# A change to a kernel

A Trainium2 kernel in raw Bass. Each change is traced through the code before it is run; then its result is given, and at the end why.

## The inputs

From the reference program:

~~~python
kernel_name = 'mk_adaln_ffn_d2_seqx_r8_23f270'
~~~

The reference program's inputs, by name, type and shape:

~~~text
x: float32 [2, 512, 128]
cond_1024: float32 [2, 128]
mask_Bx1x1xS_ff0: float32 [2, 1, 1, 512]
L0_cond_c_attn_w: float32 [128, 384]
L0_cond_c_attn_b: float32 [384]
L0_cond_c_proj_w: float32 [128, 128]
L0_cond_c_proj_b: float32 [128]
L0_cond_uk_w: float32 [128, 128]
L0_cond_uk_b: float32 [128]
L0_cond_uv_w: float32 [128, 128]
L0_cond_uv_b: float32 [128]
L0_ffn_expert_tokens: float32 [8, 128]
L0_ffn_W1: float32 [8, 128, 512]
L0_ffn_b1: float32 [8, 512]
L0_ffn_W2: float32 [8, 512, 512]
L0_ffn_b2: float32 [8, 512]
L0_ffn_W3: float32 [8, 512, 128]
L0_ffn_b3: float32 [8, 128]
L1_cond_weight: float32 [1, 128, 128, 1]
L1_ffn_gate_w: float32 [128, 8]
L1_ffn_c_fc: float32 [8, 128, 512]
L1_ffn_fc_bias: float32 [8, 1, 512]
L1_ffn_c_proj: float32 [8, 512, 128]
L1_ffn_proj_bias: float32 [8, 1, 128]
~~~

## The kernel

This version passes the check below. Parts that the changes do not touch are left out, as marked.

~~~python
from contextlib import ExitStack
import concourse.bass as bass
from concourse import mybir
ALU = mybir.AluOpType
ACT = mybir.ActivationFunctionType
F32 = mybir.dt.float32
BF16 = mybir.dt.bfloat16
F16 = mybir.dt.float16
I32 = mybir.dt.int32
U32 = mybir.dt.uint32
AX_X = mybir.AxisListType.X
P = 128
B, S, D = 2, 512, 128
R = S // P
H, HD = 16, 8
# ... lines 16 to 18 left out
E = 8
HID = 512
HC = HID // P
# ... lines 22 to 29 left out
IMG = 32
SLOTS0 = B * S
NB = (2 * B * S + E * (P - 1)) // P
CAP = int(1.25 * B * S * 2 / E)
CT = -(-CAP // P)
LAST = CAP - (CT - 1) * P
CLEAR_ROWS = 16
N_CLEAR = E * SLOTS0 // P // CLEAR_ROWS + 2
IN_UP = 16.0
W_UP = 128.0
DOWN = 1.0 / (IN_UP * W_UP)
PRODUCTS = ((0, 0), (0, 1), (1, 0))
W_TILES = HC * HC + 2 * HC
W_EARLY = HC * HC + HC
W_RING = 4
LEAD, UNROLL = 3, 4
# ... lines 46 to 51 stand in the diff
N_ROWS = ROW_IMG + B
def score_units():
    out = []
    for kc in range(KC):
        heads = 1 if kc < 2 else kc if kc == 2 else 4
# ... lines 57 to 63 left out
def build(nc, x, cond, mask, attn_w, attn_b, proj_w, proj_b, uk_w, uk_b, uv_w, uv_b,
          et, W1, b1, W2, b2, W3, b3, l1w, gate_w, c_fc, fc_b, c_proj, pr_b, out):
    ctx = ExitStack()
    with ctx:
# ... lines 68 to 74 left out
        x0_d = dram("x0_slots", (E * SLOTS0, 2 * D + 2), F16)
        x1_d = dram("x1_slots", (DUMP1 + P, D + 1), F32)
        y0_d = dram("y0_rows", (FREE1, D), F32)
        y1_d = dram("y1_rows", (FREE1 + E * CT * P, D), F32)
        def sb(name, shape, dt=F32, stack=ctx):
            return stack.enter_context(nc.sbuf_tensor(name, shape, dt))
        w2_sb = [[sb(f"w2_sb{k}{q}", [P, E * HID], F16) for q in range(2)] for k in range(HC)]
        zeros = w2_sb[HC - 1][0]
        w1_sb = [[sb(f"w1_sb{m}{q}", [P, E * P], F16) for q in range(2)] for m in range(HC)]
        w_ring = [sb(f"w_ring{n}", [P, E, P]) for n in range(W_RING)]
        x_sb = sb("x_sb", [P, B, R, D])
        sent = sb("sent", [P, B, 2, R, D + 1])
        ident = sb("ident", [P, P])
        identh = sb("identh", [P, P], F16)
# ... lines 89 to 102 left out
        free_row = sb("free_row", [P, E, CT])
        is_free = sb("is_free", [P, CT])
        top_v = sb("top_v", [P, B, R, 8])
        top_i = sb("top_i", [P, B, R, 8], U32)
        top_f = sb("top_f", [P, B, R, 8])
        oh = sb("oh", [P, 2, B, R, E])
        ohsum = sb("ohsum", [P, B, R, E])
# ... lines 110 to 112 left out
        pick = sb("pick", [P, 2, B, R, E])
        slot_f = sb("slot_f", [P, 2, B, R])
        rank_f = sb("rank_f", [P, 2, B, R])
        keep = sb("keep", [P, 2, B, R])
        slot0 = sb("slot0", [P, 2, B, R], I32)
        slot1 = sb("slot1", [P, 2, B, R], I32)
# ... lines 119 to 124 stand in the diff
        ended = sb("ended", [1, NB, E])
        endblk = sb("endblk", [1, NB, E])
        tabf = sb("tabf", [1, 5, NB])
        tab = sb("tab", [1, 2, NB], I32)
        with ExitStack() as at:
            with ExitStack() as pre:
# ... lines 131 to 135 left out
                part = sb("part", [P, 2 * B, 3, IMG + S], BF16, pre)
# ... lines 137 to 174 left out
        w3_sb = [[sb(f"w3_sb{k}{q}", [P, E * P], F16) for q in range(2)] for k in range(HC)]
        b3_sb = sb("b3_sb", [P, E * D])
        fc_sb = sb("fc_sb", [P, E, HID])
        cp_sb = sb("cp_sb", [P, E, HC, D])
        prb_sb = sb("prb_sb", [P, E, D])
        back = sb("back", [P, 2, B, R, D])
        id_all = sb("id_all", [P, NB], I32)
        id_now = sb("id_now", [P, 2], I32)
        id1 = sb("id1", [P, 4, CT], I32)
        xcT = sb("xcT", [P, B, R, P])
        with ExitStack() as f0:
            xg = sb("xg", [P, 2, 2 * D + 2], F16, f0)
            xgT = sb("xgT", [P, 2, 2, P], F16, f0)
            h32 = sb("h32", [P, 2, HID], F32, f0)
            z32 = sb("z32", [P, HID], F32, f0)
            h1 = sb("h1", [P, 2, 2, HID], F16, f0)
            h2 = sb("h2", [P, 2, 2, HID], F16, f0)
            y_sb = sb("y_sb", [P, 2, D], F32, f0)
        tg = sb("tg", [P, 2, CT, D + 1])
        tgT = sb("tgT", [P, 2, 2, CAP], F16)
# ... lines 195 to 200 stand in the diff
        (x_in, rows_in, wqkv_in, uk_in, cond_in, mask_in, misc_in, b3_in, w_hi, w_lo, l1w_in,
         zero_out) = sems(
            "x_in rows_in wqkv_in uk_in cond_in mask_in misc_in b3_in w_hi w_lo l1w_in "
            "zero_out")
        w_in = [sem(f"w_in{n}") for n in range(W_RING)]
        pool_step, dve_step, act_step, ident_ready, consts, zeroed = sems(
            "pool_step dve_step act_step ident_ready consts zeroed")
        (xT_done, xT_ready, cols_done, cols_ready, img_done, img_ready, qkv_done, qkv_ready, hi_ready,
         mid_ready, parts_ready, v_done, v_ready, simg_done, simg_ready, vimg_done, vimg_ready,
         var_ready, sqrt_ready, wc_ready, wcT_done, wcT_ready, mask_ready, kbd_ready, vplace_ready) = sems(
# ... lines 211 to 215 left out
        a_done, a_used, m_parts, s_done, exp_done, pv_done, o_ready, cnt_ready, slot_ready, tab_ready = sems(
# ... lines 217 to 219 left out
        sent0, tx_done, xgT_ready, mm1_done, gelu1_done, h1_ready, mm2_done, gelu2_done, h2_ready, \
            mm3_done, y_ready = sems(
                "sent0 tx_done xgT_ready mm1_done gelu1_done h1_ready mm2_done gelu2_done h2_ready "
                "mm3_done y_ready")
        hi1_ready, hi2_ready, z_copied, tz_done = sems("hi1_ready hi2_ready z_copied tz_done")
        xg_in = [sem(f"xg_in{n}") for n in range(2)]
        y_out = [sem(f"y_out{n}") for n in range(2)]
        back_in = [sem(f"back_in{n}") for n in range(B)]
        x1_ready, xc_done, xc_ready, xcT_done, xcT_ready, lg_done, cnt1_ready, rank1_done, slot1_ready, dl_ready, \
            th_ready, sent1 = sems(
# ... lines 230 to 235 stand in the diff
        z_out = [sem(f"z_out{n}") for n in range(2)]
        back1_in = [sem(f"back1_in{n}") for n in range(B)]
        def stepper(eng, stepped):
            steps = 0
            def step(ins):
                nonlocal steps
                steps += 1
                ins.then_inc(stepped, 1)
                eng.wait_ge(stepped, steps)
# ... lines 245 to 253 left out
        def chunk_units(kc):
            return [k + 1 for k, u in enumerate(UNITS) if u[0] == kc]
        def b_pieces():
            out = [[] for _ in range(groups + 1)]
            for c in range(groups * KC + 1):
                n, kc = divmod(c, KC)
# ... lines 260 to 262 left out
                if c:
                    out[n] += [("pv", *divmod(c - 1, KC))]
# ... lines 265 to 270 left out
        def merged(one, two):
            at = sorted([(i / len(one), 0, p) for i, p in enumerate(one)]
                        + [((i + 0.5) / len(two), 1, p) for i, p in enumerate(two)], key=lambda q: q[:2])
# ... lines 274 to 283 left out
        a_at = {p: i for i, p in enumerate(a_order)}
        pair = [ctx.enter_context(nc.psum_tensor(f"pair{n}", [P, 2, 512], F32)) for n in range(2)]
        single = [ctx.enter_context(nc.psum_tensor(f"bank{n}", [P, 512], F32)) for n in range(4, 8)]
        def bank(n):
            return pair[n // 2][:, n % 2, :] if n < 4 else single[n - 4][:, :]
        FC_BANKS = (2, 3, 6, 7)
        XC_BANKS = ((0, 1), (4, 5))
# ... lines 291 to 296 left out
        def chunk_of(w):
            n, k = divmod(w, NU)
# ... lines 299 to 309 left out
        def w_tile(n):
            cols_of = lambda c: slice(c * P, (c + 1) * P)
            by_expert = lambda t, at: t[:, :].rearrange("p (e n) -> p e n", e=E)[:, :, at]
            if n < HC * HC:
                k, m = divmod(n, HC)
                return W2[:, cols_of(k), cols_of(m)], [by_expert(t, cols_of(m)) for t in w2_sb[k]]
            k = (n - HC * HC) % HC
# ... lines 317 to 324 left out
        def _(sp):
# ... lines 326 to 337 left out
            def store_parts(b):
                for i in range(2):
# ... lines 340 to 343 left out
                    for c, m in enumerate(which):
                        sp.dma_start(rows[c * HD:(c + 1) * HD].rearrange("d h t -> h d t"),
                                     part[:, n, m, 0:width]).then_inc(rows_out[n], 16)
# ... lines 347 to 364 left out
            def load_a(n):
                b, g = divmod(n, NG)
# ... lines 367 to 371 left out
            def load_b(n):
                b, g = divmod(n, NG)
# ... lines 374 to 416 left out
                    load_block(j, LEAD + n, first[n])
            first = table(mybir.EngineType.SP, 1, REST, NB - REST)
            for i in range(REST, NB):
                load_block(0, i, first[i - REST])
# ... lines 421 to 437 stand in the diff
            for b in range(B):
                sp.wait_ge(r_ready, R * (b + 1))
                sp.dma_start(out[b].rearrange("(p r) d -> p r d", r=R), x_sb[:, b]).then_inc(out_sent, 16)
            sp.wait_ge(out_sent, 16 * B)
        @block.gpsimd
        def _(pool):
            step = stepper(pool, pool_step)
            step(pool.memset(ident[:, :], 0.0))
            pool.affine_select(out=ident[:, :], in_=ident[:, :], compare_op=ALU.not_equal, fill=1.0, base=0,
                               pattern=[[-1, P]], channel_multiplier=1).then_inc(ident_ready, 1)
# ... lines 448 to 453 left out
            pool.affine_select(out=identb[:, :], in_=identb[:, :], compare_op=ALU.not_equal, fill=1.0,
                               base=0, pattern=[[-1, P]], channel_multiplier=1)
            pool.affine_select(out=identh[:, :], in_=identh[:, :], compare_op=ALU.not_equal, fill=1.0,
                               base=0, pattern=[[-1, P]], channel_multiplier=1)
            pool.affine_select(out=causal_a[:, :], in_=causal_a[:, :], compare_op=ALU.is_ge, fill=MASKED,
                               base=0, pattern=[[-1, P]], channel_multiplier=1)
            pool.affine_select(out=causal_b[:, :], in_=causal_b[:, :], compare_op=ALU.is_ge, fill=MASKED,
                               base=0, pattern=[[1, P]], channel_multiplier=-1)
            pool.affine_select(out=tri[:, :], in_=tri[:, :], compare_op=ALU.is_ge, fill=0.0, base=-1,
                               pattern=[[1, P]], channel_multiplier=-1)
            pool.memset(mrowone[:, :, 1:IMG], 0.0)
            step(pool.affine_select(out=hmask[:, :], in_=hmask[:, :], compare_op=ALU.is_ge, fill=0.0,
                                    base=0, pattern=[[-HD, H]], channel_multiplier=1))
            step(pool.affine_select(out=hmask[:, :], in_=hmask[:, :], compare_op=ALU.is_ge, fill=0.0,
                                    base=HD - 1, pattern=[[HD, H]], channel_multiplier=-1))
            pool.tensor_copy(hsel[:, :, 0], hmask[:, :])
            pool.affine_select(out=place[:, :, 0:HD], in_=place[:, :, 0:HD], compare_op=ALU.not_equal,
                               fill=1.0, base=0, pattern=[[-HD, H], [-1, HD]], channel_multiplier=1)
            at_one = onec[:, :, HD].rearrange("p (g j) -> p g j", j=G)
# ... lines 473 to 478 stand in the diff
            pool.iota(bidx[:, :, :], [[1, NB], [0, E]], base=0, channel_multiplier=0, **any_f)
            for b in range(B):
                for k in range(2):
                    pool.iota(sent[:, b, k].bitcast(I32)[:, :, D], [[1, R]], base=1 + (k * B + b) * S,
                              channel_multiplier=R)
            pool.iota(free_row[:, :, :], [[CT * P, E], [P, CT]], base=FREE1, channel_multiplier=1, **any_f)
            pool.iota(dump[:, :], [[0, 1]], base=DUMP1, channel_multiplier=1, **any_f).then_inc(consts, 1)
# ... lines 486 to 495 left out
            x1_clear = x1_d[0:DUMP1].rearrange("(p w) d -> p w d", p=P)
# ... lines 497 to 506 left out
            def dispatch(b, k, slots, dst, signal):
                for r in range(R):
                    row = sent[:, b, k, r, :]
                    pool.indirect_dma_start(
                        dst, bass.IndirectOffsetOnAxis(ap=slots[:, k, b, r:r + 1], axis=0),
                        row.bitcast(F16) if dst is x0_d else row, None).then_inc(signal, 16)
# ... lines 513 to 519 left out
            for i in range(NB):
                if i < E // 2:
                    two = slice(2 * i, 2 * i + 2)
                    pool.dma_start(fc_sb[:, two, :], c_fc[two].rearrange("e p n -> p e n")).then_inc(l1w_in, 16)
                    pool.dma_start(cp_sb[:, two], c_proj[two].rearrange("e (c p) n -> p e c n", p=P)
                                   ).then_inc(l1w_in, 16)
                if i == E // 2:
                    pool.dma_start(prb_sb[:, :, :].rearrange("p e d -> p (e d)"),
                                   pr_b.rearrange("e o d -> (e o d)").partition_broadcast(P)
                                   ).then_inc(l1w_in, 16)
                if i:
                    pool.wait_ge(y_out[(i - 1) % 2], 16 * ((i - 1) // 2 + 1))
                pool.wait_ge(y_ready, i + 1)
                pool.indirect_dma_start(
                    y0_d, bass.IndirectOffsetOnAxis(ap=id_now[:, i % 2:i % 2 + 1], axis=0),
                    y_sb[:, i % 2, :], None).then_inc(y_out[i % 2], 16)
            for n in range(2 * B):
                k, b = divmod(n, B)
                if n < 2:
                    pool.wait_ge(slot1_ready, n + 1)
# ... lines 540 to 545 stand in the diff
                        y1_d, bass.IndirectOffsetOnAxis(ap=id1[0:k, e % 4, c:c + 1], axis=0),
                        z_sb[0:k, e % 2, c, :], None).then_inc(z_out[e % 2], 16)
        @block.scalar
        def _(act):
            act.dma_start(wqkv[:, :], attn_w).then_inc(wqkv_in, 16)
# ... lines 551 to 561 left out
            for n in range(2 * B):
                b, i = divmod(n, 2)
# ... lines 564 to 566 left out
                act.copy(part[:, n, 0, 0:w], src).then_inc(hi_ready, 1)
                act.wait_ge(mid_ready, n + 1)
                act.copy(part[:, n, 1, 0:w], res[:, i, 0:w]).then_inc(act_step, 1)
            def high_part(n):
                act.wait_ge(w_in[n % W_RING], 16 * (n // W_RING + 1))
                if n == (HC - 1) * HC:
                    act.wait_ge(zero_out, 16 * N_CLEAR)
                act.activation(w_tile(n)[1][0], w_ring[n % W_RING][:, :, :], ACT.Copy, scale=W_UP
# ... lines 575 to 602 left out
            def hidden_units(i, e, got, to, bias_row, done):
                for c in range(HC):
                    ins = act.activation(to[:, c * P:(c + 1) * P], got[:, c * P:(c + 1) * P], ACT.Gelu,
                                         bias=cols[:, bass.ds(e * HC + (bias_row + c), 1)], scale=DOWN)
# ... lines 607 to 630 left out
                for n in range(UNROLL):
                    gelu1(j, LEAD + n + 2, of[n + 2])
                    gelu2(j, LEAD + n, of[n])
            of = table(mybir.EngineType.Activation, 0, REST, NB - REST)
            for i in range(REST, NB):
# ... lines 636 to 651 stand in the diff
                    if e and c % 2 == 0:
                        act.wait_ge(hT_ready, 2 * e - 1 + c // 2)
                    act.activation(h1_32[:, c, :], bank(FC_BANKS[c])[:, 0:CAP], ACT.Gelu,
                                   bias=cols[:, ROW_FC + e * HC + c:ROW_FC + e * HC + c + 1], scale=DOWN
                                   ).then_inc(hid_done, 1)
                    if c % 2:
                        act.wait_ge(hid_done, e * HC + c + 1)
                        if e >= 2:
                            act.wait_ge(z_done, e - 1)
                        act.activation(hT[:, e % 2, 0, c - 1:c + 1, :], h1_32[:, c - 1:c + 1, :], ACT.Copy,
                                       scale=IN_UP).then_inc(hT_hi, 1)
        @block.tensor
        def _(pe):
            mm, tr = pe.matmul, pe.transpose
# ... lines 666 to 678 left out
            mm(bank(4), wqkv[:, 0:D], xT[:, 0, :], start=True, stop=True).then_inc(qkv_done, 1)
            mm(bank(5), wqkv[:, D:2 * D], xT[:, 0, :], start=True, stop=True).then_inc(qkv_done, 1)
            pe.wait_ge(cols_ready, 1)
            mm(bank(3)[:, 0:B], ukT, cols[:, ROW_IMG:ROW_IMG + B], start=True, stop=True)
            mm(bank(3)[:, B:2 * B], uvT, cols[:, ROW_IMG:ROW_IMG + B], start=True, stop=True
               ).then_inc(img_done, 1)
            pe.wait_ge(xT_ready, 2)
            mm(bank(6), wqkv[:, 0:D], xT[:, 1, :], start=True, stop=True).then_inc(qkv_done, 1)
            mm(bank(7), wqkv[:, D:2 * D], xT[:, 1, :], start=True, stop=True).then_inc(qkv_done, 1)
            for b in range(B):
                for kc in range(KC):
                    ins = mm(bank(b)[:, kc * P:(kc + 1) * P], xT[:, b, kc * P:(kc + 1) * P],
# ... lines 691 to 693 left out
            for b in range(B):
                pe.wait_ge(vplace_ready, b + 1)
                for g in range(NG):
                    ins = mm(bank(3)[:, g * P:(g + 1) * P],
# ... lines 698 to 702 left out
            for b in range(B):
                pe.wait_ge(qkv_ready, 2 * b + 1)
                for t in range(KC):
                    at_c = (b * KC + t) * H
                    ins = mm(bank(2)[:, at_c:at_c + H], q32[:, b, t * P:(t + 1) * P], kimg_bd[:, b, :],
# ... lines 708 to 718 left out
            def score(n, t, hp):
                b, g = divmod(n, NG)
                pe.wait_ge(qka_in[n % 2], 32 * (n // 2 + 1))
                n_keys = (t + 1) * P
                for i in range(2):
                    j = 2 * hp + i
                    to = a_bank(("score", n, t, hp))[:, i, :]
                    mm(to[:, 0:n_keys], qa[:, n % 2, j, t * P:(t + 1) * P],
                       ka[:, n % 2, j, IMG:IMG + n_keys], start=True, stop=False)
                    ins = mm(to[:, t * P:n_keys], identb[:, :], causal_a[:, :], start=False, stop=True)
                return ins
            def second_scores(n, k):
                v = s_index(n, k)
                to = bank(4 + v % 3)
# ... lines 733 to 767 left out
            for piece in schedule:
# ... lines 769 to 777 left out
                to = a_bank(piece)[:, 0, :]
                if kind == "score":
                    ins = score(*arg)
                elif kind == "maxT":
                    pe.wait_ge(m_parts, arg[0] + 1)
                    to = to.bitcast(BF16)
# ... lines 784 to 821 left out
            def transpose_x(j, c):
# ... lines 823 to 826 left out
                to = bank(0).bitcast(F16)
# ... lines 828 to 840 left out
            def second_layer(j, c, e):
# ... lines 842 to 845 left out
                for k in range(HC):
                    for n, (wq, hq) in enumerate(PRODUCTS):
                        ins = mm(bank(3), h1[:, s, hq, k * P:(k + 1) * P], w2_sb[k][wq][:, bass.ds(e * HID, HID)],
                                 start=(k == 0 and n == 0), stop=(k == HC - 1 and n == len(PRODUCTS) - 1))
                ins.then_inc(mm2_done, 1)
            def transpose_z(j, c):
# ... lines 852 to 855 left out
                for m in range(HC):
                    ins = tr(bank(4)[:, m * P:(m + 1) * P], z32[:, m * P:(m + 1) * P], ident[:, :])
                ins.then_inc(tz_done, 1)
            def third_layer(j, c, e):
# ... lines 860 to 863 left out
                for k in range(HC):
                    for n, (wq, hq) in enumerate(PRODUCTS):
                        ins = mm(bank(5)[:, 0:D], h2[:, s, hq, k * P:(k + 1) * P],
                                 w3_sb[k][wq][:, bass.ds(e * P, P)], start=(k == 0 and n == 0),
                                 stop=(k == HC - 1 and n == len(PRODUCTS) - 1))
# ... lines 869 to 905 left out
            def logits(b):
                pe.wait_ge(xcT_ready, b + 1)
                for r in range(R):
                    ins = mm(bank(2 + b)[:, r * E:(r + 1) * E], xcT[:, b, r, :], gate_sb[:, :], start=True,
                             stop=True)
                ins.then_inc(lg_done, 1)
            for b in range(B):
                for r in range(R):
                    pe.wait_ge(x1_ready, b * R + r + 1)
                    ins = mm(bank(XC_BANKS[b][1])[:, r * D:(r + 1) * D], x_sb[:, b, r, :], wcT_sb[:, b, :],
                             start=True, stop=True)
                ins.then_inc(xcT_done, 1)
                for r in range(R):
                    ins = mm(bank(XC_BANKS[b][0])[:, r * D:(r + 1) * D], wcT_sb[:, b, :], x_sb[:, b, r, :],
                             start=True, stop=True)
                ins.then_inc(xc_done, 1)
                logits(b)
            c1 = cntb[:, :, :, :].rearrange("p k b e -> p (k b) e")
            for n in range(2 * B):
                if n < 2:
                    pe.wait_ge(cnt1_ready, n + 1)
                to = bank(6 if n == 0 else 7)[:, n * E:(n + 1) * E]
                ins = mm(to, tri[:, :], c1[:, n, :], start=True, stop=(n == 0))
                for before in range(n):
# ... lines 930 to 944 stand in the diff
                    if e:
                        pe.wait_ge(hid_done, n - HC + 1)
                    for i, (wq, xq) in enumerate(PRODUCTS):
                        ins = mm(bank(FC_BANKS[c])[:, 0:CAP], fc16[wq][:, e, c * P:(c + 1) * P],
                                 tgT[:, e % 2, xq, :], start=(i == 0), stop=(i == len(PRODUCTS) - 1))
                    ins.then_inc(fc_done, 1)
            def project(e):
                pe.wait_ge(hT_ready, (e + 1) * 2)
                if e >= 2:
                    pe.wait_ge(z_ready, e - 1)
                for t in range(CT):
                    k = P if t < CT - 1 else LAST
                    for c in range(HC):
                        for i, (wq, hq) in enumerate(PRODUCTS):
                            ins = mm(bank(4 + e % 2)[0:k, t * P:t * P + D],
# ... lines 960 to 970 stand in the diff
                    hidden(e + 1)
                project(e)
        @block.vector
        def _(dve):
            step = stepper(dve, dve_step)
            tt, ts, copy = dve.tensor_tensor, dve.tensor_scalar, dve.tensor_copy
# ... lines 977 to 979 left out
            for b in range(B):
                step(dve.scalar_tensor_tensor(out=wc_sb[:, b, :], in0=lw_sb, scalar=float(D) ** -0.5,
                                              in1=cond_bc[:, b, :], op0=ALU.mult, op1=ALU.mult))
                step(dve.tensor_tensor_reduce(out=sq_sb, in0=wc_sb[:, b, :], in1=wc_sb[:, b, :], scale=1.0,
                                              scalar=0.0, op0=ALU.mult, op1=ALU.add,
                                              accum_out=nrm[:, b, 0:1]))
            ts(nrm[:, :, 1], nrm[:, :, 0], 1e-8, None, ALU.add).then_inc(var_ready, 1)
            dve.wait_ge(mask_in, 16)
            step(copy(mpart[:, 0, :], mask_sb[:, :]))
            step(tt(mres[:, :], mask_sb[:, :], mpart[:, 0, :], ALU.subtract))
            step(copy(mpart[:, 1, :], mres[:, :]))
            tt(mpart[:, 2, :], mres[:, :], mpart[:, 1, :], ALU.subtract).then_inc(mask_ready, 1)
            for b in range(B):
                dve.wait_ge(xT_done, b + 1)
                copy(xT[:, b, :].rearrange("d (p r) -> d r p", r=R),
                     bank(b).rearrange("d (r p) -> d r p", r=R)).then_inc(xT_ready, 1)
            dve.wait_ge(cols_done, 1)
            copy(cols[:, :], bank(2)[:, 0:N_ROWS])
            copy(ukT, bank(2)[:, P:2 * P])
            copy(uvT, bank(2)[:, 2 * P:3 * P]).then_inc(cols_ready, 1)
            dve.wait_ge(cols_ready, 1)
            def qkv(n):
                b, i = divmod(n, 2)
                dve.wait_ge(qkv_done, n + 1)
                if i == 0:
                    ts(q32[:, b, :], bank(4 + n), cols[:, ROW_QKV:ROW_QKV + 1], SM_SCALE, ALU.add, ALU.mult
                       ).then_inc(qkv_ready, 1)
                else:
                    ts(k32[:, b, IMG:], bank(4 + n), cols[:, ROW_QKV + 1:ROW_QKV + 2], None, ALU.add
                       ).then_inc(qkv_ready, 1)
            def residue(n):
                b, i = divmod(n, 2)
# ... lines 1012 to 1014 left out
                tt(res[:, i, 0:w], src, part[:, n, 0, 0:w], ALU.subtract).then_inc(mid_ready, 1)
            def last_part(n):
                b, i = divmod(n, 2)
                w = IMG + S if i else S
                dve.wait_ge(act_step, n + 1)
                tt(part[:, n, 2, 0:w], res[:, i, 0:w], part[:, n, 1, 0:w], ALU.subtract
# ... lines 1021 to 1024 left out
            step(ts(vimg[:, :], bank(3)[:, B:2 * B], cols[:, ROW_UV:ROW_UV + 1], None, ALU.add))
            step(ts(k32[:, :, 0], bank(3)[:, 0:B], cols[:, ROW_UK:ROW_UK + 1], None, ALU.add))
# ... lines 1027 to 1029 left out
            for b in range(B):
                ins = ts(kimg_bd[:, b, :], hmask[:, :], k32[:, b, 0:1], None, ALU.mult)
# ... lines 1032 to 1034 left out
            ts(vplace, place, vimg[:, 0:1], None, ALU.mult).then_inc(vplace_ready, 1)
# ... lines 1036 to 1038 left out
            for b in range(B):
                dve.wait_ge(v_done, b + 1)
                tt(v_sb[:, b, :, :, 0:HD], bank(b).rearrange("p (k h d) -> p k h d", k=KC, h=H),
                   vb_bc[:, :].rearrange("p (o h d) -> p o h d", o=1, h=H).broadcast_to([P, KC, H, HD]),
                   ALU.add).then_inc(v_ready, 1)
            dve.wait_ge(vimg_done, 1)
            tt(vimg_bd[:, 0], bank(3).rearrange("p (h c) -> p h c", c=32), onec, ALU.add
               ).then_inc(vimg_ready, 1)
            ts(vplace, place, vimg[:, 1:2], None, ALU.mult).then_inc(vplace_ready, 1)
# ... lines 1048 to 1067 left out
            copy(wcT_sb[:, :, :].rearrange("p b i -> p (b i)"), bank(3)[:, 0:B * P]).then_inc(wcT_ready, 1)
            dve.wait_ge(simg_ready, 1)
            def low_part(n):
                dve.wait_ge(w_hi, n + 1)
                _, (hi, lo) = w_tile(n)
                dve.scalar_tensor_tensor(out=lo, in0=w_ring[n % W_RING][:, :, :], scalar=W_UP, in1=hi,
                                         op0=ALU.mult, op1=ALU.subtract).then_inc(w_lo, 1)
            def maxima(n, first, last):
# ... lines 1076 to 1081 left out
                for at_step in range(first, last):
# ... lines 1083 to 1092 left out
                    else:
                        tt(mp[:, :, 2, :], mr[:, :, :], mp[:, :, 1, :], ALU.subtract).then_inc(m_parts, 1)
# ... lines 1095 to 1106 left out
            for piece in schedule:
# ... lines 1108 to 1112 left out
                if kind == "pv":
                    n, kc = arg
                    if kc == KC - 1:
# ... lines 1116 to 1118 left out
                        copy(o_sb[:, n % O_RING, :], bank(7)).then_inc(o_ready, 1)
# ... lines 1120 to 1132 left out
                elif kind == "maxT":
# ... lines 1134 to 1136 left out
                    copy(mrow[:, n % 2, :], flat.bitcast(BF16)[0:3 * G, 0:S]).then_inc(a_used, 1)
# ... lines 1138 to 1145 left out
                elif kind == "onT":
                    b, r = arg
                    copy(onT[:, r, :], flat[:, 0:P]).then_inc(a_used, 1)
                elif kind == "aT":
                    b, = arg
                    ts(aT[:, :, :].rearrange("p r q -> p (r q)"), flat, cols[:, ROW_PROJ:ROW_PROJ + 1], None,
                       ALU.add).then_inc(a_used, 1)
# ... lines 1153 to 1162 left out
                elif kind == "route":
                    b, = arg
                    copy(lg[:, b].rearrange("p r e -> p (r e)"), flat[:, 0:R * E]).then_inc(a_used, 1)
# ... lines 1166 to 1170 left out
                    copy(cntb[:, 0, b, :], cnt[:, 0, b, :]).then_inc(cnt_ready, 1)
                elif kind == "count":
                    b, = arg
                    tt(rank[:, 0, b, 0, :], flat[:, 0:E], base0[:, :], ALU.add).then_inc(a_used, 1)
# ... lines 1175 to 1181 left out
                    copy(slot0[:, :, b, :], slot_f[:, :, b, :]).then_inc(slot_ready, 1)
                else:
# ... lines 1184 to 1198 left out
                    step(ts(tabf[:, 3, :], tabf[:, 2, :], float(P), None, ALU.mult))
                    step(dve.scalar_tensor_tensor(out=tabf[:, 4, :], in0=tabf[:, 0, :], scalar=float(SLOTS0),
                                                  in1=tabf[:, 3, :], op0=ALU.mult, op1=ALU.add))
                    ts(tab[:, 0, :], tabf[:, 0, :], float(E - 1), None, ALU.min)
                    ts(tab[:, 1, :], tabf[:, 4, :], float(E * SLOTS0 - P), None, ALU.min
                       ).then_inc(tab_ready, 1)
            def copy_x(j, c):
# ... lines 1206 to 1209 left out
                copy(id_all[:, bass.ds(i, 1)], xg[:, s, 2 * D:].bitcast(I32))
                copy(xgT[:, s].rearrange("p q n -> p (q n)"), bank(0).bitcast(F16)[:, 0:2 * P]
                     ).then_inc(xgT_ready, 1)
            def copy_z(j, c):
# ... lines 1214 to 1217 left out
                copy(z32[:, :], bank(3)).then_inc(z_copied, 1)
            def split_1(j, c):
# ... lines 1220 to 1223 left out
                ts(h1[:, s, 0, :], h32[:, 0], IN_UP, None, ALU.mult).then_inc(hi1_ready, 1)
                dve.wait_ge(hi1_ready, i + 1)
                dve.scalar_tensor_tensor(out=h1[:, s, 1, :], in0=h32[:, 0], scalar=IN_UP, in1=h1[:, s, 0, :],
                                         op0=ALU.mult, op1=ALU.subtract).then_inc(h1_ready, 1)
            def split_2(j, c):
# ... lines 1229 to 1232 left out
                ts(h2[:, s, 0, :], h32[:, 1], IN_UP, None, ALU.mult).then_inc(hi2_ready, 1)
                dve.wait_ge(hi2_ready, i + 1)
                dve.scalar_tensor_tensor(out=h2[:, s, 1, :], in0=h32[:, 1], scalar=IN_UP, in1=h2[:, s, 0, :],
                                         op0=ALU.mult, op1=ALU.subtract).then_inc(h2_ready, 1)
            def result(j, c, e):
# ... lines 1238 to 1242 left out
                copy(id_now[:, s:s + 1], id_all[:, bass.ds(i, 1)])
                dve.scalar_tensor_tensor(out=y_sb[:, s, :], in0=bank(5)[:, 0:D], scalar=DOWN,
                                         in1=b3_sb[:, bass.ds(e * D, D)], op0=ALU.mult, op1=ALU.add
# ... lines 1246 to 1272 left out
            for i in range(REST, NB):
                copy_z(0, i)
                if i + 3 < NB:
                    copy_x(0, i + 3)
                if i + 2 < NB:
                    split_1(0, i + 2)
# ... lines 1279 to 1284 stand in the diff
                for r in range(R):
                    dve.scalar_tensor_tensor(out=x_sb[:, b, r, :], in0=back[:, 0, b, r, :], scalar=0.5,
# ... lines 1287 to 1297 stand in the diff
                choose(b)
                step(dve.tensor_reduce(cnt[:, :, b, :], oh[:, :, b].rearrange("p k r e -> p k e r"), AX_X,
                                       ALU.add))
                copy(cntb[:, :, b, :], cnt[:, :, b, :]).then_inc(cnt1_ready, 1)
            def slots(first, last, got):
# ... lines 1303 to 1305 left out
                oh_s = oh[:, :, :, :, :].rearrange(sets)[:, first:last]
                step(copy(rank_s[:, :, 0, :], got.rearrange("p (q e) -> p q e", e=E)))
                for r in range(1, R):
                    step(tt(rank_s[:, :, r, :], rank_s[:, :, r - 1, :], oh_s[:, :, r - 1, :], ALU.add))
                flat4 = lambda t: t.rearrange("p q r e -> p (q r) e")
                flat3 = lambda t: t[:, :, :, :].rearrange("p k b r -> p (k b r)")[:, first * R:last * R]
                pick_f = flat4(pick[:, :, :, :, :].rearrange(sets)[:, first:last])
                step(tt(pick_f, flat4(oh_s), flat4(rank_s), ALU.mult))
                step(dve.tensor_reduce(flat3(rank_f), pick_f, AX_X, ALU.add))
                ts(flat3(keep), flat3(rank_f), float(CAP), None, ALU.is_lt)
                for q in range(first, last):
                    ins = dve.scalar_tensor_tensor(out=slot_f[:, q // B, q % B, :], in0=top_f[:, q % B, :, q // B],
                                                   scalar=float(CAP), in1=rank_f[:, q // B, q % B, :],
                                                   op0=ALU.mult, op1=ALU.add)
                step(ins)
                step(dve.scalar_tensor_tensor(out=flat3(slot_f), in0=flat3(slot_f), scalar=dump[:, 0:1],
# ... lines 1322 to 1348 stand in the diff
                                         ).then_inc(tgT_ready, 1)
            def split_h(e):
                for half in range(2):
                    mine = slice(2 * half, 2 * half + 2)
                    dve.wait_ge(hT_hi, 2 * e + half + 1)
                    dve.scalar_tensor_tensor(out=hT[:, e % 2, 1, mine, :], in0=h1_32[:, mine, :], scalar=IN_UP,
                                             in1=hT[:, e % 2, 0, mine, :], op0=ALU.mult, op1=ALU.subtract
                                             ).then_inc(hT_ready, 1)
            def add_bias(e):
                dve.wait_ge(z_done, e + 1)
                if e >= 2:
                    dve.wait_ge(z_out[e % 2], 16 * CT * (e // 2))
                got = bank(4 + e % 2)
                dve.scalar_tensor_tensor(out=z_sb[:, e % 2, 0:CT - 1, :],
                                         in0=got[:, 0:(CT - 1) * D].rearrange("p (c d) -> p c d", d=D),
                                         scalar=DOWN, in1=prb_sb[:, e:e + 1, :].broadcast_to([P, CT - 1, D]),
                                         op0=ALU.mult, op1=ALU.add)
                dve.scalar_tensor_tensor(out=z_sb[0:LAST, e % 2, CT - 1, :],
# ... lines 1367 to 1383 stand in the diff
                    split_h(e + 1)
                add_bias(e)
            for q in range(B * R):
                b, r = divmod(q, R)
                if r == 0:
                    dve.wait_ge(back1_in[b], 32)
                step(dve.scalar_tensor_tensor(out=x_sb[:, b, r, :], in0=back[:, 0, b, r, :],
                                              scalar=p_sb[:, 0, b, r:r + 1], in1=x_sb[:, b, r, :],
                                              op0=ALU.mult, op1=ALU.add))
                dve.scalar_tensor_tensor(out=x_sb[:, b, r, :], in0=back[:, 1, b, r, :],
                                         scalar=p_sb[:, 1, b, r:r + 1], in1=x_sb[:, b, r, :],
                                         op0=ALU.mult, op1=ALU.add).then_inc(r_ready, 1)
# ... lines 1396 to 1401 left out
def kernel(**inputs):
# ... lines 1403 to 1412 left out
    for i, (shape, dtype) in enumerate(_OUTS):
# ... lines 1414 to 1418 left out
~~~

## The check

Each version is built for the chip and then run in the instruction-level simulator with its race detector on. The run must end, and the outputs must be finite and agree with the reference within bounds. A version can fail by a data race, a semaphore race, a deadlock, NaN or inf, wrong values, a read of memory that it has not written, or a refusal by the build. The simulator fills memory that was never written with NaN and refuses most reads of bytes that still belong to an earlier tile.

## Change 1, to the kernel above

~~~diff
--- before.py
+++ after.py
@@ -46,6 +46,8 @@
 LOOPS = (NB - LEAD - 4) // UNROLL
 REST = LEAD + LOOPS * UNROLL
 DUMP1 = E * CAP
+EARLY = 2
+PREPARED = 5
 ROW_B1, ROW_B2, ROW_FC, ROW_QKV, ROW_PROJ, ROW_UK, ROW_UV, ROW_ET, ROW_IMG = (
     0, E * HC, 2 * E * HC, 3 * E * HC, 3 * E * HC + 3, 3 * E * HC + 4, 3 * E * HC + 5,
     3 * E * HC + 6, 3 * E * HC + 6 + E)
@@ -119,6 +121,8 @@
         p_sb = sb("p_sb", [P, 2, B, R])
         dl = sb("dl", [P, B, R])
         th = sb("th", [P, B, R])
+        sel = sb("sel", [P, B, R, E])
+        slot_no = sb("slot_no", [P, CAP], F16)
         nbge = sb("nbge", [1, E, SLOTS0 // P])
         nblk = sb("nblk", [1, E])
         cumb = sb("cumb", [1, E])
@@ -195,6 +199,12 @@
         hT = sb("hT", [P, 2, 2, HC, CAP], F16)
         z_sb = sb("z_sb", [P, 2, CT, D])
         fc16, cp16 = ([t[:, :].rearrange("p (e n) -> p e n", e=E) for t in w2_sb[k]] for k in range(2))
+        onehot = [t[:, 0:B * R * CAP].rearrange("p (q n) -> p q n", q=B * R)
+                  for t in (w2_sb[2][1], w2_sb[3][1])]
+        xc16 = [w2_sb[3][0][:, q * B * R * D:(q + 1) * B * R * D].rearrange("p (b n) -> p b n", b=B)
+                for q in range(2)]
+        tg_early = [w1_sb[e][0][:, :].bitcast(F32)[:, 0:CT * (D + 1)].rearrange("p (c d) -> p c d", c=CT)
+                    for e in range(EARLY)]
         h1_32 = w2_sb[2][0][:, :].bitcast(F32)[:, 0:HC * CAP].rearrange("p (c n) -> p c n", c=HC)
         def sems(names):
             return [sem(n) for n in names.split()]
@@ -230,6 +240,8 @@
                 "x1_ready xc_done xc_ready xcT_done xcT_ready lg_done cnt1_ready rank1_done slot1_ready dl_ready "
                 "th_ready sent1")
         fc_hi, fc_lo, hid_done, hT_hi = sems("fc_hi fc_lo hid_done hT_hi")
+        xc_hi, xc_lo, onehot_ready, early_done, tgT_hi, early_in, id_ready = sems(
+            "xc_hi xc_lo onehot_ready early_done tgT_hi early_in id_ready")
         tt_done, tgT_ready, fc_done, hT_ready, z_done, z_ready, r_ready, out_sent = sems(
             "tt_done tgT_ready fc_done hT_ready z_done z_ready r_ready out_sent")
         tg_in = [sem(f"tg_in{n}") for n in range(2)]
@@ -421,17 +433,19 @@
             for s in range(2):
                 sp.wait_ge(y_out[s], 16 * ((NB - s + 1) // 2))
             collect(y0_d, back_in)
-            def load_expert(e):
-                if e >= 2:
+            def load_expert(e, to, signal):
+                if e >= EARLY + 2:
                     sp.wait_ge(tgT_ready, e - 1)
                 whole = e * CAP + (CT - 1) * P
-                sp.dma_start(tg[:, e % 2, 0:CT - 1], x1_d[e * CAP:whole, :]
-                             .rearrange("(c p) d -> p c d", p=P)).then_inc(tg_in[e % 2], 16)
-                sp.dma_start(tg[0:LAST, e % 2, CT - 1], x1_d[whole:whole + LAST, :]
-                             ).then_inc(tg_in[e % 2], 16)
+                sp.dma_start(to[:, 0:CT - 1], x1_d[e * CAP:whole, :]
+                             .rearrange("(c p) d -> p c d", p=P)).then_inc(signal, 16)
+                sp.dma_start(to[0:LAST, CT - 1], x1_d[whole:whole + LAST, :]).then_inc(signal, 16)
             sp.wait_ge(sent1, 16 * B * R * 2)
-            for e in range(E):
-                load_expert(e)
+            for e in (EARLY, EARLY + 1, *range(EARLY), *range(EARLY + 2, E)):
+                if e < EARLY:
+                    load_expert(e, tg_early[e], early_in)
+                else:
+                    load_expert(e, tg[:, e % 2], tg_in[e % 2])
             for s in range(2):
                 sp.wait_ge(z_out[s], 16 * CT * (E // 2))
             collect(y1_d, back1_in)
@@ -473,6 +487,7 @@
             pool.affine_select(out=at_one, in_=at_one, compare_op=ALU.not_equal, fill=1.0, base=0,
                                pattern=[[0, NG], [-32, G]], channel_multiplier=1)
             any_f = {"allow_small_or_imprecise_dtypes": True}
+            pool.iota(slot_no[:, :], [[1, CAP]], base=1, channel_multiplier=0, **any_f)
             pool.iota(iota_e[:, :, :], [[0, R], [1, E]], base=0, channel_multiplier=0, **any_f)
             pool.iota(base0[:, :], [[SLOTS0, E]], base=0, channel_multiplier=0, **any_f)
             pool.iota(tcut[:, :, :], [[0, E], [P, SLOTS0 // P]], base=0, channel_multiplier=0, **any_f)
@@ -540,6 +555,8 @@
                 dispatch(b, k, slot1, x1_d, sent1)
             for e in range(E):
                 pool.wait_ge(z_ready, e + 1)
+                if e < EARLY:
+                    pool.wait_ge(id_ready, e + 1)
                 for c in range(CT):
                     k = P if c < CT - 1 else LAST
                     pool.indirect_dma_start(
@@ -636,16 +653,27 @@
                 if i + 2 < NB:
                     gelu1(0, i + 2, of[i + 2 - REST])
                 gelu2(0, i, of[i - REST])
-            for b in range(B):
-                act.wait_ge(xcT_done, b + 1)
-                act.copy(xcT[:, b].rearrange("p r n -> p (r n)"), bank(XC_BANKS[b][1])).then_inc(xcT_ready, 1)
-            act.wait_ge(dl_ready, 1)
-            act.activation(th[:, :, :], dl[:, :, :], ACT.Tanh, scale=0.5).then_inc(th_ready, 1)
             act.wait_ge(l1w_in, 16 * (E + 1))
             for e in range(E):
                 act.activation(fc16[0][:, e], fc_sb[:, e], ACT.Copy, scale=W_UP)
                 act.activation(cp16[0][:, e], cp_sb[:, e].rearrange("p c d -> p (c d)"), ACT.Copy, scale=W_UP
                                ).then_inc(fc_hi, 1)
+            for b in range(B):
+                act.wait_ge(xcT_done, b + 1)
+                act.copy(xcT[:, b].rearrange("p r n -> p (r n)"), bank(XC_BANKS[b][1])).then_inc(xcT_ready, 1)
+                act.wait_ge(xc_done, b + 1)
+                for k in range(2):
+                    ins = act.copy(sent[:, b, k, :, 0:D],
+                                   bank(XC_BANKS[b][0]).rearrange("p (r d) -> p r d", d=D))
+                ins.then_inc(xc_ready, 1)
+                act.activation(xc16[0][:, b], bank(XC_BANKS[b][0]), ACT.Copy, scale=IN_UP).then_inc(xc_hi, 1)
+            for e in range(EARLY):
+                act.wait_ge(early_done, 2 * e + 1)
+                if e >= 2:
+                    act.wait_ge(fc_done, (e - 1) * HC)
+                act.copy(tgT[:, e % 2, 0, :], bank(0)[:, 0:CAP]).then_inc(tgT_hi, 1)
+            act.wait_ge(dl_ready, 1)
+            act.activation(th[:, :, :], dl[:, :, :], ACT.Tanh, scale=0.5).then_inc(th_ready, 1)
             for e in range(E):
                 for c in range(HC):
                     act.wait_ge(fc_done, e * HC + c + 1)
@@ -930,15 +958,26 @@
                     ins = mm(to, onesb[:, :], c1[:, before, :], start=False, stop=(before == n - 1))
                 if n in (0, 2 * B - 1):
                     ins.then_inc(rank1_done, 1)
+            def gather(e):
+                for part, (parts_made, bank_read) in enumerate(((xc_hi, tgT_hi), (xc_lo, tgT_ready))):
+                    pe.wait_ge(parts_made, B)
+                    if e:
+                        pe.wait_ge(bank_read, e)
+                    for q in range(B * R):
+                        pe.wait_ge(onehot_ready, e * B * R + q + 1)
+                        b, r = divmod(q, R)
+                        ins = mm(bank(part)[:, 0:CAP], xc16[part][:, b, r * D:(r + 1) * D], onehot[e % 2][:, q, :],
+                                 start=(q == 0), stop=(q == B * R - 1))
+                    ins.then_inc(early_done, 1)
             def transpose_t(e):
-                pe.wait_ge(tg_in[e % 2], 32 * (e // 2 + 1))
-                if e >= 2:
-                    pe.wait_ge(tgT_ready, e - 1)
+                pe.wait_ge(tg_in[e % 2], 32 * ((e - EARLY) // 2 + 1))
+                pe.wait_ge(tgT_ready, max(e - 1, EARLY))
                 for c in range(CT):
                     k = P if c < CT - 1 else LAST
                     ins = tr(bank(e % 2)[:, c * P:c * P + k], tg[0:k, e % 2, c, 0:D], ident[0:k, 0:k])
                 ins.then_inc(tt_done, 1)
             def hidden(e):
+                pe.wait_ge(fc_lo, e + 1)
                 pe.wait_ge(tgT_ready, e + 1)
                 for c in range(HC):
                     n = e * HC + c
@@ -960,11 +999,18 @@
                                      hT[:, e % 2, hq, c, t * P:t * P + k], cp16[wq][:, e, c * D:(c + 1) * D],
                                      start=(c == 0 and i == 0), stop=(c == HC - 1 and i == len(PRODUCTS) - 1))
                 ins.then_inc(z_done, 1)
-            pe.wait_ge(fc_lo, E)
-            transpose_t(0)
-            transpose_t(1)
-            hidden(0)
-            for e in range(E):
+            gather(0)
+            for e in range(EARLY):
+                if e + 1 < EARLY:
+                    gather(e + 1)
+                hidden(e)
+                if e:
+                    project(e - 1)
+            project(EARLY - 1)
+            transpose_t(EARLY)
+            transpose_t(EARLY + 1)
+            hidden(EARLY)
+            for e in range(EARLY, E):
                 if e + 2 < E:
                     transpose_t(e + 2)
                 if e + 1 < E:
@@ -1279,6 +1325,15 @@
                 result(0, i - 1, of[i - REST])
                 split_2(0, i)
             result(0, NB - 1, of[NB - REST])
+            def split_weights(e):
+                dve.wait_ge(fc_hi, e + 1)
+                for raw, (hi, lo) in ((fc_sb[:, e], fc16), (cp_sb[:, e].rearrange("p c d -> p (c d)"), cp16)):
+                    ins = dve.scalar_tensor_tensor(out=lo[:, e], in0=raw, scalar=W_UP, in1=hi[:, e],
+                                                   op0=ALU.mult, op1=ALU.subtract)
+                ins.then_inc(fc_lo, 1)
+            dve.wait_ge(l1w_in, 16 * (E + 1))
+            for e in range(PREPARED):
+                split_weights(e)
             for b in range(B):
                 dve.wait_ge(back_in[b], 32)
                 step(tt(back[:, 0, b], back[:, 0, b], back[:, 1, b], ALU.add))
@@ -1287,11 +1342,8 @@
                                              in1=x_sb[:, b, r, :], op0=ALU.mult, op1=ALU.add
                                              ).then_inc(x1_ready, 1)
             dve.memset(tg[:, :, CT - 1, :], 0.0)
-            def copy_xc(b):
-                dve.wait_ge(xc_done, b + 1)
-                for k in range(2):
-                    ins = copy(sent[:, b, k, :, 0:D], bank(XC_BANKS[b][0]).rearrange("p (r d) -> p r d", d=D))
-                ins.then_inc(xc_ready, 1)
+            for e in range(EARLY):
+                dve.memset(tg_early[e][:, CT - 1, :], 0.0)
             def choices(b):
                 dve.wait_ge(lg_done, b + 1)
                 step(copy(lg[:, b].rearrange("p r e -> p (r e)"), bank(2 + b)[:, 0:R * E]))
@@ -1322,27 +1374,38 @@
                                               in1=flat3(keep), op0=ALU.subtract, op1=ALU.mult))
                 ts(flat3(slot1), flat3(slot_f), dump[:, 0:1], None, ALU.add).then_inc(slot1_ready, 1)
             choices(0)
-            copy_xc(0)
             dve.wait_ge(rank1_done, 1)
             slots(0, 1, bank(6)[:, 0:E])
             choices(1)
-            copy_xc(1)
             dve.wait_ge(rank1_done, 2)
             slots(1, 2 * B, bank(7)[:, E:2 * B * E])
-            tt(dl[:, :, :], top_v[:, :, :, 0], top_v[:, :, :, 1], ALU.subtract).then_inc(dl_ready, 1)
-            dve.wait_ge(th_ready, 1)
-            ts(p_sb[:, 0], th[:, :, :], 0.5, 0.5, ALU.mult, ALU.add)
-            step(ts(p_sb[:, 1], th[:, :, :], -0.5, 0.5, ALU.mult, ALU.add))
+            tt(ohsum[:, :, :, :], oh[:, 0], oh[:, 1], ALU.add)
+            step(tt(sel[:, :, :, :], pick[:, 0], pick[:, 1], ALU.add))
+            step(tt(sel[:, :, :, :], sel[:, :, :, :], ohsum[:, :, :, :], ALU.add))
+            def mark(e):
+                if e >= 2:
+                    dve.wait_ge(early_done, 2 * (e - 1))
+                for q in range(B * R):
+                    b, r = divmod(q, R)
+                    ts(onehot[e % 2][:, q, :], slot_no[:, :], sel[:, b, r, e:e + 1], None, ALU.is_equal
+                       ).then_inc(onehot_ready, 1)
+            def copy_low(e):
+                dve.wait_ge(early_done, 2 * e + 2)
+                dve.wait_ge(tgT_hi, e + 1)
+                if e >= 2:
+                    dve.wait_ge(fc_done, (e - 1) * HC)
+                copy(tgT[:, e % 2, 1, :], bank(1)[:, 0:CAP]).then_inc(tgT_ready, 1)
+            def result_rows(e, ids):
+                step(ts(is_free[:, :], ids, 0.0, None, ALU.is_equal))
+                step(tt(is_free[:, :], is_free[:, :], free_row[:, e, :], ALU.mult))
+                return tt(id1[:, e % 4, :], is_free[:, :], ids, ALU.add)
             def copy_t(e):
                 dve.wait_ge(tt_done, e + 1)
                 if e >= 2:
                     dve.wait_ge(fc_done, (e - 1) * HC)
                 if e >= 4:
                     dve.wait_ge(z_out[e % 2], 16 * CT * (e // 2 - 1))
-                ids = tg[:, e % 2].bitcast(I32)
-                step(ts(is_free[:, :], ids[:, :, D], 0.0, None, ALU.is_equal))
-                step(tt(is_free[:, :], is_free[:, :], free_row[:, e, :], ALU.mult))
-                tt(id1[:, e % 4, :], is_free[:, :], ids[:, :, D], ALU.add)
+                result_rows(e, tg[:, e % 2].bitcast(I32)[:, :, D])
                 step(ts(tgT[:, e % 2, 0, :], bank(e % 2)[:, 0:CAP], IN_UP, None, ALU.mult))
                 dve.scalar_tensor_tensor(out=tgT[:, e % 2, 1, :], in0=bank(e % 2)[:, 0:CAP], scalar=IN_UP,
                                          in1=tgT[:, e % 2, 0, :], op0=ALU.mult, op1=ALU.subtract
@@ -1367,17 +1430,37 @@
                                          in0=got[0:LAST, (CT - 1) * D:CT * D], scalar=DOWN,
                                          in1=prb_sb[0:LAST, e, :], op0=ALU.mult, op1=ALU.add
                                          ).then_inc(z_ready, 1)
-            dve.wait_ge(l1w_in, 16 * (E + 1))
-            for e in range(E):
-                dve.wait_ge(fc_hi, e + 1)
-                for raw, (hi, lo) in ((fc_sb[:, e], fc16), (cp_sb[:, e].rearrange("p c d -> p (c d)"), cp16)):
-                    ins = dve.scalar_tensor_tensor(out=lo[:, e], in0=raw, scalar=W_UP, in1=hi[:, e],
-                                                   op0=ALU.mult, op1=ALU.subtract)
-                ins.then_inc(fc_lo, 1)
-            copy_t(0)
-            copy_t(1)
-            split_h(0)
-            for e in range(E):
+            mark(0)
+            for b in range(B):
+                ins = dve.scalar_tensor_tensor(out=xc16[1][:, b].rearrange("p (r d) -> p r d", d=D),
+                                               in0=sent[:, b, 0, :, 0:D], scalar=IN_UP,
+                                               in1=xc16[0][:, b].rearrange("p (r d) -> p r d", d=D),
+                                               op0=ALU.mult, op1=ALU.subtract).then_inc(xc_lo, 1)
+            for e in range(EARLY):
+                if e + 1 < EARLY:
+                    mark(e + 1)
+                copy_low(e)
+                if e:
+                    split_h(e - 1)
+                    if e >= 2:
+                        add_bias(e - 2)
+            tt(dl[:, :, :], top_v[:, :, :, 0], top_v[:, :, :, 1], ALU.subtract).then_inc(dl_ready, 1)
+            dve.wait_ge(th_ready, 1)
+            ts(p_sb[:, 0], th[:, :, :], 0.5, 0.5, ALU.mult, ALU.add)
+            step(ts(p_sb[:, 1], th[:, :, :], -0.5, 0.5, ALU.mult, ALU.add))
+            if EARLY >= 2:
+                add_bias(EARLY - 2)
+            split_h(EARLY - 1)
+            add_bias(EARLY - 1)
+            for e in range(PREPARED, E):
+                split_weights(e)
+            dve.wait_ge(early_in, 32 * EARLY)
+            for e in range(EARLY):
+                result_rows(e, tg_early[e].bitcast(I32)[:, :, D]).then_inc(id_ready, 1)
+            copy_t(EARLY)
+            copy_t(EARLY + 1)
+            split_h(EARLY)
+            for e in range(EARLY, E):
                 if e + 2 < E:
                     copy_t(e + 2)
                 if e + 1 < E:
~~~

### Trace

1. The diff, hunk by hunk.
- Constants: `EARLY = 2`, `PREPARED = 5`.
- New SBUF: `sel`, `slot_no`.
- Aliases: `onehot` in `w2_sb[2][1]` and `w2_sb[3][1]`, `xc16` in `w2_sb[3][0]`, `tg_early` in `w1_sb[0][0]` and `w1_sb[1][0]`.
- Semaphores: `xc_hi xc_lo onehot_ready early_done tgT_hi early_in id_ready`.
- SP: expert loads go in the order 2, 3, 0, 1, 4..7, with experts 0 and 1 into `tg_early`.
- Pool: a `slot_no` iota, and an `id_ready` wait for e < 2.
- ACT: weight high parts come first. Then come the xcT, `sent` and `xc16[0]` copies, the `tgT` high copies, the `dl_ready` wait with tanh, and the hidden loop.
- PE: `gather` into banks 0 and 1 for experts 0 and 1; `hidden` waits `fc_lo`; new main order.
- DVE: `split_weights` in two portions, `copy_xc` removed, `sel`, `mark`, `copy_low`, `result_rows`, and the `dl`/`p_sb` block moved behind the early experts.

2. Sizes. CAP = int(1.25·1024·2/8) = 320, CT = 3, LAST = 64. `onehot` needs 8·320 = 2560 of 4096 halves. `xc16` needs 2·1024 = 2048 of 4096. `tg_early` needs 3·129 = 387 of 512 words. `h1_32` takes 5120 of the 8192 bytes of `w2_sb[2][0]`, which no new alias shares. All aliases fit and are disjoint. `sel` (256 B) and `slot_no` (640 B) are small growth. A gather output is 320 fp32, inside one bank.

3. Are the old weights still being read when ACT writes `fc16[0]` early? ACT has just run `gelu2(0, NB-1)`. Its input is the transposed z, made from `z32`, which DVE copied from bank 3 after the last second layer. The w2 reads are therefore over, although the waits inside `gelu2` are in left-out lines. The wait `l1w_in, 16 * (E + 1)` = 144 matches 4 + 4 + 1 DMAs.

4. `tg_early` memsets. They stand on DVE before `slots`, whose `slot1_ready` leads Pool to `sent1`, on which SP waits before loading. SP's first `tgT_ready` wait is at e = 4, for the value 3. That value comes from `copy_t(2)`, the reader of `tg[:, 0]`. The index is right.

5. `sent` is now written by ACT. Pool's dispatch waits only for `slot1_ready, n + 1`, and the removed `copy_xc` used to stand before it on DVE. Is it still ordered? For b = 0: PE issues the rank matmuls after `logits(1)`, which waits `xcT_ready` 2. ACT raises that after the b = 0 `sent` copies, and its queue is strict FIFO. So b = 0 is ordered.

6. For b = 1: `slot1_ready` 2 follows `rank1_done` 2, `cnt1_ready` 2, `lg_done` 2 and `xcT_ready` 2. ACT writes `sent[:, 1]` after raising `xcT_ready` 2. No printed wait of Pool covers it, and `xc_ready` has no printed waiter on this path. The DVE low part reads `sent[:, b, 0]` and `xc16[0][:, b]` with no `xc_hi` wait either. This is an open ordering fault for b = 1. In time the reads come many DVE instructions later, so the data would probably be right. The printed code still does not order them.

7. PE gather. `gather(0)` waits `xc_hi` 2, so ACT has read banks 0, 1 and 4. It then waits for `onehot_ready` 1..8 from `mark(0)`. The low half waits `xc_lo` 2. `early_done` becomes 1, then 2. ACT copies bank 0 at `early_done` 1 and raises `tgT_hi` to 1. DVE `copy_low(0)` waits `early_done` 2 and `tgT_hi` 1, then raises `tgT_ready` to 1. `gather(1)` waits `tgT_hi` 1, `tgT_ready` 1 and `onehot_ready` 16 (`mark(1)` runs before `copy_low(0)`). It takes `early_done` to 3 and 4. ACT makes `tgT_hi` 2 and `copy_low(1)` makes `tgT_ready` 2. No cycle so far.

8. PE then runs `hidden(0)`: `fc_lo` 1 and `tgT_ready` 1 are met, and `fc_done` goes to 4. Next is `hidden(1)`, which needs `hid_done` from n - HC + 1 = 1, an increment made by ACT's Gelu.

9. Does ACT reach that Gelu? After its two `tgT_hi` copies, ACT's next lines are `act.wait_ge(dl_ready, 1)` and the tanh. Only after them comes `for e in range(E)` with `fc_done`, Gelu, `hid_done` and `.then_inc(hT_hi, 1)`. ACT therefore needs `dl_ready` = 1 before any `hT_hi`.

10. Who raises `dl_ready`? The old line after `slots(1, 2 * B, ...)` is deleted. The new one, `tt(dl[:, :, :], ...).then_inc(dl_ready, 1)`, stands after DVE's `for e in range(EARLY)` loop. Run that loop by hand:
- e = 0: `mark(1)`, `copy_low(0)`; `if e` is false.
- e = 1: `e + 1 < EARLY` is false, then `copy_low(1)`, and `if e:` leads to `split_h(0)`.

`split_h(0)` begins with `dve.wait_ge(hT_hi, 2 * 0 + 0 + 1)`, a wait for 1.

11. Could `hT_hi` be 1 by then from elsewhere? Its only printed increment is in ACT's hidden loop, behind the `dl_ready` wait. The semaphore is named for the second FFN and starts at zero. DVE holds at `hT_hi` ≥ 1 with the `dl` instruction behind it on its own stream, while ACT holds at `dl_ready` ≥ 1 with the `hT_hi` producer behind it. Each stream runs in order, so neither can pass. With EARLY = 1 the `split_h` call in the loop would not run, but EARLY is 2.

12. The rest of the machine then stops: PE in `hidden(1)` at `hid_done` 1, Pool at `z_ready` 1, and SP at `tgT_ready` 3 or later at `z_out`. The remaining code, briefly. The `id_ready` counts 1 and 2 match Pool's two waits. `early_in` 32·2 = 64 matches four DMAs. `tg_in` 32·((e-2)//2+1) matches the load order. `fc_lo` reaches 8 by 5 + 3. None of this can help the blocked pair.

13. Weighing. The circle ACT → `dl_ready` → DVE → `hT_hi` → ACT holds on every schedule and depends on printed lines only. The unordered b = 1 accesses of `sent` and `xc16[0]` come earlier in the program and are the rival. They would be the report if the detector objects to the missing edge before the run stops. The certain stop ranks first, so the forecast is that the run does not end.

Verdict before the run: it deadlocks (chance of passing: 3 in 100).

### Result

The version failed with a data race.

~~~text
RaceCondition: Single-core race (core 0)
READ(sent) without proper synchronization with prior op WRITE(sent) which is Activation instruction #347, but this READ is only synchronized with Activation instructions through #346. The current op is SDMA packets on SWDGE queue 0 (qPoolDynamic) engines 0,1,2,3,4,5,6,7,8,9,10,11,12,13,14,15 (#82 on engine 0).
Prior Instruction I-1872 : ACT TensorCopy wait:S[xc_done]>=2 out=[dt.float32@sent_set+1032:[[2064, 128], [129, 4], [1, 128]]] in=[dt.float32@bank4_set:[[512, 128], [1, 512]]] 
Current Instruction I-639 :  PL DMACopy out=[dt.float32@x1_slots_set:[[129, 2688], [1, 129]]] in=[dt.float32@sent_set+1032:[[2064, 128], [1, 129]], dt.int32@slot1_set+4:[[16, 128], [1, 1]], R[Pool_last_index_637]] queue=qPoolDynamic mode=Copy oob_is_err=True cce_op=AluOpType.bypass single_packet=False ant_dge_precooked=False  update:S[sent1]+=16
~~~

## Trying a fix

Step 6 found it: the Pool DMA I-639 reads `sent` at +1032, the b = 1 rows, while ACT #347 writes them. Pool needs `xc_ready`; the DVE low part needs `xc_hi`. Steps 9 to 11's `dl_ready` circle is mended, and `copy_t`'s `tt_done` count too.

~~~diff
--- before.py
+++ after.py
@@ -553,4 +553,5 @@
                 if n < 2:
                     pool.wait_ge(slot1_ready, n + 1)
+                    pool.wait_ge(xc_ready, n + 1)
                 dispatch(b, k, slot1, x1_d, sent1)
             for e in range(E):
@@ -1401,5 +1402,5 @@
                 return tt(id1[:, e % 4, :], is_free[:, :], ids, ALU.add)
             def copy_t(e):
-                dve.wait_ge(tt_done, e + 1)
+                dve.wait_ge(tt_done, e - EARLY + 1)
                 if e >= 2:
                     dve.wait_ge(fc_done, (e - 1) * HC)
@@ -1433,8 +1434,10 @@
             mark(0)
             for b in range(B):
+                dve.wait_ge(xc_hi, b + 1)
                 ins = dve.scalar_tensor_tensor(out=xc16[1][:, b].rearrange("p (r d) -> p r d", d=D),
                                                in0=sent[:, b, 0, :, 0:D], scalar=IN_UP,
                                                in1=xc16[0][:, b].rearrange("p (r d) -> p r d", d=D),
                                                op0=ALU.mult, op1=ALU.subtract).then_inc(xc_lo, 1)
+            tt(dl[:, :, :], top_v[:, :, :, 0], top_v[:, :, :, 1], ALU.subtract).then_inc(dl_ready, 1)
             for e in range(EARLY):
                 if e + 1 < EARLY:
@@ -1445,5 +1448,4 @@
                     if e >= 2:
                         add_bias(e - 2)
-            tt(dl[:, :, :], top_v[:, :, :, 0], top_v[:, :, :, 1], ALU.subtract).then_inc(dl_ready, 1)
             dve.wait_ge(th_ready, 1)
             ts(p_sb[:, 0], th[:, :, :], 0.5, 0.5, ALU.mult, ALU.add)
~~~

ACT raises `xc_ready` and `xc_hi` once per b, after the `sent` copies, so both readers are ordered. `dl_ready` now precedes `split_h(0)`, which breaks the circle. `transpose_t(2)` makes the first `tt_done` increment, yet `copy_t(2)` waited for 3, a second stop that step 12 missed; the wait is now 1. No new wait closes a circle. The left-out waits around reused weight tiles remain the main risk. Chance of passing: 85 in 100.

The patched version failed with a data race.

~~~text
RaceCondition: Single-core race (core 0)
WRITE(is_free) without proper synchronization with prior op READ(is_free) which is DVE instruction #615, but this WRITE is only synchronized with DVE instructions through #614.
Prior Instruction I-6211 : DVE TensorTensor wait:S[dve_step]>=129 out=[dt.int32@id1_set:[[12, 128], [1, 3]]] in=[dt.float32@is_free_set:[[3, 128], [1, 3]], dt.int32@w1_sb00_set+128:[[512, 128], [129, 3]]] op=AluOpType.add  update:S[id_ready]++1
Current Instruction I-6212 : DVE TensorScalarPtr out=[dt.float32@is_free_set:[[3, 128], [1, 3]]] in=[dt.int32@w1_sb10_set+128:[[512, 128], [129, 3]], 0] op0=AluOpType.is_equal reverse0=False op1=AluOpType.bypass reverse1=False apply_transpose=False is_tensor_scalar_addr=False is_scalar_tensor_tensor=False is_tensor_tensor_scan=False negate_second_output=False  update:S[dve_step]++1
~~~

### A second try, on top of the first

The race on `sent` is gone, and neither of the two stops shows; a fault they hid now does. The prior op I-6211, DVE #615, is the `tt` that `result_rows(0, ...)` returns: it reads `is_free` and raises `id_ready`. The current op I-6212 is the first `ts` of `result_rows(1, ...)`, which rewrites `is_free` while DVE is synchronized only through #614, the stepped multiply that I-6211 waited for at `dve_step` 129. Change 1 set two `result_rows` calls back to back. Inside `copy_t` a stepped `tgT` write follows that read, so the next call is ordered there. The early loop lacks such a wait, also before `copy_t(EARLY)`. DVE must wait for its own `id_ready` increment after each early call; this reuses the existing signal and covers both places.

~~~diff
--- before.py
+++ after.py
@@ -1460,4 +1460,5 @@
             for e in range(EARLY):
                 result_rows(e, tg_early[e].bitcast(I32)[:, :, D]).then_inc(id_ready, 1)
+                dve.wait_ge(id_ready, e + 1)
             copy_t(EARLY)
             copy_t(EARLY + 1)
~~~

The waits for `id_ready` 1 and 2 are met by the DVE instruction just before each, so no circle can form, and Pool's two waits keep their counts. The next writer of `is_free` is then ordered after the last read, in `result_rows(1, ...)` and in `copy_t(2)`. Later `copy_t` calls keep their stepped write. What remains is the late expert loop, which this run did not show clean; its `tt_done`, `tg_in` and `z_out` counts recount correctly. Chance of passing: 88 in 100.

The patched version passed the check.

The run bears out the ordering of `sent` and `is_free`; it was not on a chip. The `xc_hi` hunk was not tried alone. The patch cures the faults and keeps the early experts. It gives up the late place of `dl`. The `xc_ready` wait for `n = 0` and the `xc_hi` wait for `b = 0` repeat step 5's order. "DVE must wait" is too strong: separate `is_free` tiles would also do.

## Why change 1 failed

A read must be ordered after the write it depends on, however late it runs; an overwrite must be ordered after the last read of the old value, and the check asks this within DVE too. Before the change `copy_xc(1)` stood on DVE ahead of `slots(1, 2 * B, ...)`, so `slot1_ready` carried the order.

The Trainium skill, in "Trainium Architecture — The Big Picture", calls unsynchronised concurrent access to the same memory a real hazard. Stale rows on a chip are possible but not shown, and neither is an early overwrite of `is_free`.

The trace in hindsight. Step 6 found the missing edge. Step 13 then failed with "The certain stop ranks first". The missing edge is independent of the schedule, and the message fires at the DMA. Pool's dispatch for `b = 1` needs only `slot1_ready` 2, raised before DVE reaches `mark(0)` and `split_h(0)`; a hang appears only once everything has stopped.

The circle of steps 9 to 11 follows from the printed lines (never run alone). In the patched version `dl_ready` is raised before the early loop, and the first patched run got past `split_h(0)`.

Step 12 passed over `dve.wait_ge(tt_done, e + 1)`. PE runs only `transpose_t(2)` and `transpose_t(3)`, giving 2, before `hidden(2)` waits `tgT_ready` 3, while `copy_t(2)` wants 3: a second hang by the printed lines. The first patched run stopped before `copy_t(2)`, so it did not test that count. Step 12's "or later at `z_out`" for SP is also false, since `tgT_ready` never reaches 3 in the stopped run.

Step 12 also checked the `id_ready` counts for Pool and missed that the two early `result_rows` calls share `is_free`.

To carry over. When a copy moves to another engine, check whether the reader's semaphore chain includes the copy itself or only an earlier instruction of that engine. A missing edge between a DMA and another access, both issued before a hang, is reported before the hang. When a helper is called in a new place, check what ordered its scratch tile between calls in the old one.
